# Re-timing of the row-maximum reduction, its three-part split and transpose, and two ScalarE evacuations inside the pipelined attention step

A Trainium2 kernel in raw Bass, reviewed for correctness before it was run.

## The reference

~~~python
import numpy as np
import jax
import jax.numpy as jnp
def _softmax(x, axis=-1):
    return jax.nn.softmax(x, axis=axis)
def _gelu(x):
    return jax.nn.gelu(x, approximate=True)
def _silu(x):
    return jax.nn.silu(x)
def _sigmoid(x):
    return jax.nn.sigmoid(x)
def _layernorm(x, axis=-1, eps=1e-05):
    m = jnp.mean(x, axis=axis, keepdims=True)
    v = jnp.var(x, axis=axis, keepdims=True)
    return (x - m) / jnp.sqrt(v + eps)
def _scatter_add(tgt, idx, src, axis=0):
    return tgt.at[idx].add(src)
def _segment_sum(src, seg, n):
    return jax.ops.segment_sum(src, seg, n)
kernel_name = 'mk_adaln_d1_jaxref_r8_ed8d82'
def setup_inputs(seed: int=0):
    np.random.seed(seed)
    _w = jnp.asarray
    def _L0_attn_setup():
        import math
        import jax, jax.numpy as jnp
        import numpy as np
        B, T, E, H = (2, 256, 256, 16)
        D = E // H
        def _alibi_slopes(n):
            start = 2.0 ** (-2.0 ** (-(math.log2(n) - 3)))
            return np.array([start * start ** i for i in range(n)], dtype=np.float32)
        key = jax.random.key(seed)
        ks = jax.random.split(key, 5)
        w_scale = 0.02
        return {'x': jax.random.normal(ks[0], (B, T, E), dtype=jnp.float32), 'Wq': jax.random.normal(ks[1], (E, E), dtype=jnp.float32) * w_scale, 'bq': jnp.zeros((E,), jnp.float32), 'Wk': jax.random.normal(ks[2], (E, E), dtype=jnp.float32) * w_scale, 'bk': jnp.zeros((E,), jnp.float32), 'Wv': jax.random.normal(ks[3], (E, E), dtype=jnp.float32) * w_scale, 'bv': jnp.zeros((E,), jnp.float32), 'Wo': jax.random.normal(ks[4], (E, E), dtype=jnp.float32) * w_scale, 'bo': jnp.zeros((E,), jnp.float32), 'slopes': jnp.asarray(_alibi_slopes(H))}
    _L0_attn_in = _L0_attn_setup()
    def _L0_ffn_setup():
        import jax, jax.numpy as jnp
        import numpy as np
        TOP_K = 4
        NUM_EXPERTS = 16
        key = jax.random.key(seed)
        ks = jax.random.split(key, 6)
        B, S, H, I, E = (2, 128, 256, 224, NUM_EXPERTS)
        return {'x': jax.random.normal(ks[0], (B, S, H), dtype=jnp.float32), 'router_w': jax.random.normal(ks[1], (E, H), dtype=jnp.float32) * 0.02, 'expert_bias': jnp.zeros((E,), dtype=jnp.float32), 'gate_proj': jax.random.normal(ks[2], (E, H, I), dtype=jnp.float32) * 0.02, 'up_proj': jax.random.normal(ks[3], (E, H, I), dtype=jnp.float32) * 0.02, 'down_proj': jax.random.normal(ks[4], (E, I, H), dtype=jnp.float32) * 0.02}
    _L0_ffn_in = _L0_ffn_setup()
    _L0_c = _w((lambda *s: np.random.randn(*s).astype(np.float32) * 0.05)(1, 256))
    _L0_wmod = _w((lambda *s: np.random.randn(*s).astype(np.float32) * 0.05)(256, 6 * 256) * 256 ** (-0.5))
    _d = {'L0_attn_x': _L0_attn_in['x'], 'L0_attn_Wq': _L0_attn_in['Wq'], 'L0_attn_bq': _L0_attn_in['bq'], 'L0_attn_Wk': _L0_attn_in['Wk'], 'L0_attn_bk': _L0_attn_in['bk'], 'L0_attn_Wv': _L0_attn_in['Wv'], 'L0_attn_bv': _L0_attn_in['bv'], 'L0_attn_Wo': _L0_attn_in['Wo'], 'L0_attn_bo': _L0_attn_in['bo'], 'L0_attn_slopes': _L0_attn_in['slopes'], 'L0_ffn_router_w': _L0_ffn_in['router_w'], 'L0_ffn_expert_bias': _L0_ffn_in['expert_bias'], 'L0_ffn_gate_proj': _L0_ffn_in['gate_proj'], 'L0_ffn_up_proj': _L0_ffn_in['up_proj'], 'L0_ffn_down_proj': _L0_ffn_in['down_proj'], 'L0_c': _L0_c, 'L0_wmod': _L0_wmod}
    _x0 = _d['L0_attn_x']
    _d['L0_attn_x'] = jax.random.normal(jax.random.fold_in(jax.random.key(seed), 1), (1, 1024, 256), dtype=_x0.dtype)
    del _x0
    return _d
def reference(L0_attn_x, L0_attn_Wq, L0_attn_bq, L0_attn_Wk, L0_attn_bk, L0_attn_Wv, L0_attn_bv, L0_attn_Wo, L0_attn_bo, L0_attn_slopes, L0_ffn_router_w, L0_ffn_expert_bias, L0_ffn_gate_proj, L0_ffn_up_proj, L0_ffn_down_proj, L0_c, L0_wmod):
    def _L0_attn_ref(x, Wq, bq, Wk, bk, Wv, bv, Wo, bo, slopes):
        import math
        import jax, jax.numpy as jnp
        import numpy as np
        B, T, E, H = (2, 256, 256, 16)
        D = E // H
        def _alibi_slopes(n):
            start = 2.0 ** (-2.0 ** (-(math.log2(n) - 3)))
            return np.array([start * start ** i for i in range(n)], dtype=np.float32)
        b, t, e = x.shape
        h, d = (H, e // H)
        scaling = d ** (-0.5)
        q = (jnp.einsum('bte,fe->btf', x, Wq) + bq) * scaling
        k = jnp.einsum('bte,fe->btf', x, Wk) + bk
        v = jnp.einsum('bte,fe->btf', x, Wv) + bv
        q = q.reshape(b, t, h, d)
        k = k.reshape(b, t, h, d)
        v = v.reshape(b, t, h, d)
        scores = jnp.einsum('bihd,bjhd->bhij', q, k)
        pos = jnp.arange(t)
        alibi = -jnp.abs(pos[None, :] - pos[:, None]).astype(scores.dtype)
        scores = scores + slopes[:, None, None] * alibi
        probs = jax.nn.softmax(scores.astype(jnp.float32), axis=-1).astype(scores.dtype)
        out = jnp.einsum('bhij,bjhd->bihd', probs, v).reshape(b, t, e)
        return jnp.einsum('bte,fe->btf', out, Wo) + bo
    def _L0_ffn_ref(x, router_w, expert_bias, gate_proj, up_proj, down_proj):
        import jax, jax.numpy as jnp
        import numpy as np
        TOP_K = 4
        NUM_EXPERTS = 16
        logits = jnp.einsum('bsh,eh->bse', x, router_w) + expert_bias
        scores = jax.nn.softmax(logits, axis=-1)
        top_w, top_idx = jax.lax.top_k(scores, TOP_K)
        top_w = top_w / jnp.sum(top_w, axis=-1, keepdims=True)
        g = jnp.einsum('bsh,khe->bske', x, gate_proj)
        u = jnp.einsum('bsh,khe->bske', x, up_proj)
        act = jax.nn.silu(g) * u
        out = jnp.einsum('bske,keh->bskh', act, down_proj)
        sel = jnp.take_along_axis(out, top_idx[..., None], axis=2)
        return jnp.sum(sel * top_w[..., None], axis=2)
    x = L0_attn_x
    mod = (_silu(L0_c) @ L0_wmod).reshape(L0_c.shape[0], 6, 1, -1)
    sa, ca, ga, sb, cb, gb = (mod[:, 0], mod[:, 1], mod[:, 2], mod[:, 3], mod[:, 4], mod[:, 5])
    ga = (2 * (ga >= 0) - 1) * jnp.maximum(jnp.abs(ga), 0.25)
    gb = (2 * (gb >= 0) - 1) * jnp.maximum(jnp.abs(gb), 0.25)
    h = _layernorm(x, axis=-1) * (1 + ca) + sa
    x = x + ga * _L0_attn_ref(h, L0_attn_Wq, L0_attn_bq, L0_attn_Wk, L0_attn_bk, L0_attn_Wv, L0_attn_bv, L0_attn_Wo, L0_attn_bo, L0_attn_slopes)
    h = _layernorm(x, axis=-1) * (1 + cb) + sb
    x = x + gb * _L0_ffn_ref(h, L0_ffn_router_w, L0_ffn_expert_bias, L0_ffn_gate_proj, L0_ffn_up_proj, L0_ffn_down_proj)
    return x
_drawn_inputs = setup_inputs
def setup_inputs(seed=0):
    import zlib
    import numpy as np
    out = dict(_drawn_inputs(seed))
    spreads = {'L0_attn_bq': (0.0, 0.8),
     'L0_attn_bk': (0.0, 0.8),
     'L0_attn_bv': (0.0, 0.8),
     'L0_attn_bo': (0.0, 0.331),
     'L0_ffn_expert_bias': (0.0, 0.8)}
    factors = {'L0_attn_Wq': 8.0,
     'L0_attn_Wk': 8.0,
     'L0_attn_Wv': 8.0,
     'L0_attn_Wo': 6.051,
     'L0_attn_slopes': 8.0,
     'L0_ffn_router_w': 8.0,
     'L0_ffn_gate_proj': 8.0,
     'L0_ffn_up_proj': 8.0,
     'L0_ffn_down_proj': 8.0}
    for name, (base, spread) in spreads.items():
        noise = np.random.default_rng([zlib.crc32(name.encode()), seed]).standard_normal(out[name].shape)
        drawn = base * np.exp(spread * noise) if base else spread * noise
        out[name] = jnp.asarray(drawn.astype(out[name].dtype))
    for name, factor in factors.items():
        out[name] = (out[name] * factor).astype(out[name].dtype)
    return out
~~~

## The kernel before

This version passed the check below.

Parts that the change does not touch are left out, as marked.

~~~python
from contextlib import ExitStack
import numpy as np
import concourse.bass as bass
from concourse import mybir
F32 = mybir.dt.float32
BF16 = mybir.dt.bfloat16
U32 = mybir.dt.uint32
I32 = mybir.dt.int32
ALU = mybir.AluOpType
ACT = mybir.ActivationFunctionType
AX_X = mybir.AxisListType.X
P = 128
T = 1024
NT = T // P
E = 256
KE = E // P
H = 16
D = E // H
VW = D + 1
CH = 512
NCH = T // CH
TC = CH // P
LN_EPS = 1e-5
GATE_MIN = 0.25
HT = P // D
Q_PARTS = (0, 0, 1, 0, 1, 2)
K_PARTS = (0, 1, 0, 2, 1, 0)
R_QK = 6 * D
R_AL = 6 * TC
R_M = 3
R_ALL = R_QK + R_AL + R_M
W_DIST = T + (NT - 1) * P
DIST0 = (NT - 1) * P
SLOTS = 4
NX = 16
TOPK = 4
INTER = 224
IH = INTER // 2
NTAB = 48
MAX_TILES = (T * TOPK + NX * (P - 1)) // P
def host_constants():
# ... lines 42 to 50 left out
    t = np.arange(T)
    rows = [((t // P) % TC == k) * 1.0 for k in range(TC)]
    qrows = np.stack(rows * 3 + [r * (t % P) for r in rows] * 3)
    merge = np.zeros((P, NCH * VW), np.float32)
    for g in range(4):
# ... lines 56 to 74 left out
def adaln_block(nc, a, out):
    with ExitStack() as ctx:
        def sb(name, shape, dt=F32):
            return ctx.enter_context(nc.sbuf_tensor(name, shape, dt))
        def sem(name):
            return ctx.enter_context(nc.semaphore(name))
        def dram(name, shape, dt):
            return nc.dram_tensor(name, shape, dt, kind="Internal").ap()
# ... lines 83 to 150 left out
        junk = sb("junk", [P, 2, CH], BF16)
        mx = sb("mx", [P, 2, NT, NCH])
        negm = sb("negm", [P, 2, NT])
        m_rest = sb("m_rest", [P, NT])
        m_part = sb("m_part", [P, 2, R_M, NT], BF16)
# ... lines 156 to 206 left out
        ps = ctx.enter_context(nc.psum_tensor("ps", [P, 8, CH], F32))
# ... lines 208 to 242 left out
        max_ready = sem("max_ready")
        max_used = sem("max_used")
        negm_done = sem("negm_done")
        mT_ready = sem("mT_ready")
        m_chain = sem("m_chain")
# ... lines 248 to 302 left out
        N_GROUPS = 22
# ... lines 304 to 313 left out
        def is0(i):
            return isinstance(i, int) and i == 0
        def steps(eng, step):
            for c in (-2, -1, 0):
# ... lines 318 to 331 left out
        def kind(i, c):
            if isinstance(i, int):
                h = 4 * i + c
                return h + 2 < H, 0 <= h + 1 < H, h >= 0, h >= 1
            return True, True, True, True
        @block.sync
        def _(sp):
# ... lines 339 to 357 left out
            def store_qk(f):
                for w, (rows, parts) in enumerate(((q_rows, Q_PARTS), (k_rows, K_PARTS))):
                    sp.wait_ge(qk_split, 4 * f + 2 * w + 2)
                    for g, part in enumerate(parts):
                        sp.dma_start(rows[HT * f:HT * f + HT, D * g:D * g + D, :],
                                     qk_part[:, w, f, part, :]).then_inc(qk_stored[f], 16)
            def load_head(i, c):
# ... lines 365 to 374 left out
            def step(i, c):
                _, rows, _, _ = kind(i, c)
                if not isinstance(i, int) or 2 <= 4 * i + c + 3 < H:
                    if not isinstance(i, int) or 4 * i + c >= 1:
                        sp.wait_ge(st_ready, at(i, c, k=NT))
                    load_head(i, c + 3)
                if rows:
                    g = c + 1
                    sp.wait_ge(m_evac, at(i, g) + 1)
                    sp.dma_start(m_rows[at(i, g)].rearrange("r i x -> (r i) x"), m_row[:]).then_inc(m_stored, 16)
                    sp.wait_ge(m_stored, at(i, g, k=16) + 16)
                    sp.dma_start(q_st[R_QK + R_AL:R_ALL, g % SLOTS, :],
                                 m_rows[at(i, g)].rearrange("r i x -> r (i x)")).then_inc(m_in, 16)
                if is0(i) and c == -1:
                    store_qk(1)
                    sp.wait_ge(qk_stored[1], 16 * 12)
            steps(sp, step)
            for hf in range(NCH):
                sp.wait_ge(xn_done, TC * hf + TC)
                sp.dma_start(xn_rows.rearrange("(t p) e -> p t e", p=P)[:, TC * hf:TC * hf + TC, :],
                             xn[:, TC * hf:TC * hf + TC, :]).then_inc(xn_stored, 16)
            for s in range(4):
                sp.wait_ge(scattered[s], 16 * len(range(s, MAX_TILES, 4)))
            for t in range(NT):
                s = t % 6
                if t >= 6:
                    sp.wait_ge(acc_done, t - 6 + 1)
                sp.dma_start(z_sb[s], z_rows.rearrange("(j t p) e -> p t j e", p=P, j=TOPK)[:, t]).then_inc(z_in[s], 16)
            for t in range(NT):
                sp.wait_ge(acc_done, t + 1)
                sp.dma_start(out[P * t:P * t + P, :], x_sb[:, t, :]).then_inc(out_stored, 16)
            sp.wait_ge(out_stored, 16 * NT)
        @block.scalar
        def _(act):
            act.dma_start(cond[:], a["c"].rearrange("o (k p) -> p (o k)", p=P), allow_slow_non_contiguous=True).then_inc(cond_in, 16)
            act.dma_start(wmod[:], a["wmod"].rearrange("(k p) m -> p k m", p=P)).then_inc(wmod_in, 16)
            for n, b in enumerate(("bq", "bk")):
                act.dma_start(qk_bias[:, n, :], a[b].rearrange("(k p) -> p k", p=P), allow_slow_non_contiguous=True).then_inc(consts_in, 16)
            act.dma_start(v_bias[:], on_partitions(a["bv"], P)).then_inc(consts_in, 16)
            act.dma_start(o_bias[:], on_partitions(a["bo"], P)).then_inc(consts_in, 16)
            act.dma_start(merge[:], a["merge"]).then_inc(consts_in, 16)
            act.dma_start(x_bias[:], on_partitions(a["expert_bias"], P)).then_inc(late_in, 16)
            act.dma_start(triangle[:].rearrange("p a b -> p (a b)"), a["triangle"].bitcast(BF16)).then_inc(late_in, 16)
            act.dma_start(route[:], a["route"]).then_inc(late_in, 16)
            act.wait_ge(cond_in, 16)
            act.activation(cond_silu[:], cond[:], ACT.Silu).then_inc(silu_done, 1)
            act.wait_ge(var_done, 1)
            act.activation(std[:], std[:], ACT.Sqrt).then_inc(std_done, 1)
            act.wait_ge(mod_done, 1)
            for g in range(4):
                ch, k = g // KE, g % KE
                act.wait_ge(pe_group, XT0 + g + 1)
                act.activation(hT[:, k, CH * ch:CH * ch + CH], ps[:, (XT0 + g) % 8, :], ACT.Identity,
                               bias=modc[:, 0, k:k + 1], scale=modc[:, 1, k:k + 1]).then_inc(act_evac, 1)
            act.wait_ge(consts_in, 16 * 5)
            act.wait_ge(q_bias_done, 1)
            n = 0
            for g0, w, f in ((Q0, 0, 0), (K0, 1, 0), (Q1, 0, 1), (K1, 1, 1)):
                for ch in range(NCH):
                    g = g0 + ch
                    act.wait_ge(pe_group, g + 1)
                    if n:
                        act.wait_ge(qk_split, n)
                    bias = q_bias_s[:, f:f + 1] if w == 0 else qk_bias[:, 1, f:f + 1]
                    act.activation(qk_f[:], ps[:, g % 8, :], ACT.Identity, bias=bias,
                                   scale=D ** -0.5 if w == 0 else 1.0).then_inc(act_evac, 1)
                    n += 1
            def step(i, c):
                _, rows, probabilities, output = kind(i, c)
                for j in range(NT):
                    if probabilities:
                        first = is0(i) and c == 0
                        act.wait_ge(st_ready, at(i, c, k=NT) + j + 1)
                        if not first or j >= 4:
                            act.wait_ge(pv_done, at(i, c, k=4) + (j - 4) // 2 + 1)
                        act.activation(probs[:, j % 4, :], ps_st[j % 2].rearrange("p b n -> p (b n)"),
                                       ACT.Exp).then_inc(exp_done, 1)
                    if output and j == 2:
                        evac_o(i, c - 1)
                    if rows and j == 2:
                        evac_rows(i, c + 1)
            def evac_o(i, c):
                act.wait_ge(pv_done, at(i, c, k=4) + 4)
                if not (is0(i) and c == 0):
                    act.wait_ge(ot_ready, at(i, c) + 1)
                act.copy(o_sb[:], ps_o).then_inc(o_evac, 1)
            def evac_rows(i, g):
                act.wait_ge(mT_ready, at(i, g) + 1)
                if not (is0(i) and g == 0):
                    act.wait_ge(m_stored, at(i, g, k=16))
                act.copy(m_row[:], ps_misc[0:R_M * NT, 256:256 + P]).then_inc(m_evac, 1)
            steps(act, step)
            evac_o(3, 3)
            for t in range(NT):
                act.wait_ge(attT_ready, t + 1)
                if t >= 2:
                    act.wait_ge(y1_ready, t - 1)
                act.copy(attT[:, t % 2], ps[:, t % 2, 0:E].rearrange("p (k n) -> p k n", k=KE)).then_inc(attT_evac, 1)
                if t % TC == TC - 1:
                    hf = t // TC
                    act.wait_ge(var2_done, hf + 1)
                    act.activation(std[:, TC * hf:TC * hf + TC], std[:, TC * hf:TC * hf + TC], ACT.Sqrt).then_inc(std2_done, 1)
            for g in range(4):
                hf, k = g // KE, g % KE
                act.wait_ge(xnT_ready, g + 1)
                act.activation(hT[:, k, CH * hf:CH * hf + CH], ps[:, 4 + g, :], ACT.Identity,
                               bias=modc[:, 3, k:k + 1], scale=modc[:, 4, k:k + 1]).then_inc(xnT_evac, 1)
            act.wait_ge(top_shift, 1)
            act.activation(top_e, top_w, ACT.Exp).then_inc(top_exp, 1)
            def tile(i, c):
                k = 4 * i + c if isinstance(i, int) else None
                if k is None or 0 <= k < MAX_TILES:
                    act.wait_ge(gu_ready, at(i, c) + 1)
                    if k is None or k >= 2:
                        act.wait_ge(hid_done, at(i, c) - 1)
                    act.activation(silu[:, c % 2, :], ps[:, 2 + c % 2, 0:INTER], ACT.Silu).then_inc(silu2_done, 1)
                if k is None or 0 <= k - 1 < MAX_TILES:
                    act.wait_ge(hidT_ready, at(i, c - 1) + 1)
                    if k is None or k - 1 >= 2:
                        act.wait_ge(y_ready, at(i, c - 1) - 1)
                    act.copy(hidT[0:IH, (c - 1) % 2], ps[0:IH, 4 + (c - 1) % 2, 0:2 * P].rearrange("p (a n) -> p a n", a=2)).then_inc(hidT_evac, 1)
                if k is None or k + 1 < MAX_TILES:
                    act.wait_ge(xgT_ready, at(i, c + 1) + 1)
                    if k is None or k + 1 >= 2:
                        act.wait_ge(gu_ready, at(i, c + 1) - 1)
                    act.activation(xT[:, (c + 1) % 2, 0, :], ps[:, 0, 0:P], ACT.Identity,
                                   bias=modc[:, 3, 0:1], scale=modc[:, 4, 0:1]).then_inc(xT_act, 1)
            tiles(act, tile, -1, MAX_TILES + 1)
        @block.gpsimd
        def _(pool):
            pool.memset(v_st[:], 0.0).then_inc(v_init, 1)
            pool.wait_ge(v_init, 1)
            pool.memset(v_st[:, :, :, D:D + 1], 1.0).then_inc(v_init, 1)
            def make_bias(i, c):
                s = c % 2
                first = isinstance(i, int) and 4 * i + c < 2
                if not first:
                    pool.wait_ge(bias_done, at(i, c, k=2) - 2)
                pool.tensor_copy(slope_now[:, s, :], slopes[:, bass.ds(at(i, c), 1)]).then_inc(slope_cp, 1)
                pool.wait_ge(slope_cp, at(i, c) + 1)
                if not first:
                    pool.wait_ge(max_used, at(i, c - 1, k=16))
                settle(pool)
                pool.tensor_scalar(bias_t[:, s, :], dist[:], slope_now[:, s, :], None, ALU.mult).then_inc(bias_done, 1)
                if not isinstance(i, int) or 4 * i + c >= SLOTS:
                    pool.wait_ge(st_ready, at(i, c - 3, k=NT))
                settle(pool)
# ... lines 522 to 536 left out
            def step(i, c):
                static = isinstance(i, int)
                h = 4 * i + c if static else None
                if static and h == 0:
                    for f in range(KE):
                        pool.wait_ge(qk_stored[f], 16 * 12)
# ... lines 543 to 547 left out
                if not static or h + 3 < H:
                    make_bias(i, c + 3)
                if is0(i) and c == -1:
                    pool.wait_ge(v_init, 2)
                    pool.wait_ge(v_done, 4)
# ... lines 553 to 583 left out
        def _(dve):
# ... lines 585 to 610 left out
            dve.wait_ge(pe_group, MODC + 1)
            dve.tensor_copy(modc[:].rearrange("p m k -> p (m k)"), ps[:, MODC, 0:6 * KE]).then_inc(dve_evac, 1)
            dve.wait_ge(dve_evac, MODC + 1)
            dve.tensor_copy(rwT[:].rearrange("p k n -> p (k n)"), ps[:, MODC, 32:32 + KE * NX]).then_inc(wo_done, 1)
            for m in (1, 4):
                last = dve.tensor_scalar(modc[:, m, :], modc[:, m, :], 1.0, None, ALU.add)
            last.then_inc(mod_done, 1)
            dve.wait_ge(pe_group, GATE + 1)
            link(dve.tensor_copy(gates[:].rearrange("p g e -> p (g e)"), ps[:, GATE, :]))
            link(dve.tensor_scalar(gsign[:], gates[:], 0.0, 2.0, ALU.is_ge, ALU.mult))
            dve.wait_ge(dve_chain, chain[0])
            dve.tensor_scalar(gsign[:], gsign[:], -1.0, None, ALU.add).then_inc(dve_evac, 1)
            dve.wait_ge(dve_evac, GATE + 1)
            link(dve.scalar_tensor_tensor(out=gates[:], in0=gates[:], scalar=-1.0, in1=gates[:],
                                          op0=ALU.mult, op1=ALU.max))
            link(dve.scalar_tensor_tensor(out=gates[:], in0=gates[:], scalar=GATE_MIN, in1=gsign[:],
                                          op0=ALU.max, op1=ALU.mult))
            dve.tensor_copy(ident_b[:], ident[:])
            dve.wait_ge(consts_in, 16 * 5)
            dve.tensor_tensor(wo_sb[:], wT[:, 3], gates[:, 0:1, :].broadcast_to([P, KE, E]), ALU.mult).then_inc(wo_done, 1)
            link(dve.tensor_tensor(o_bias[:], o_bias[:], gates[:, 0, :], ALU.mult))
            dve.tensor_scalar(q_bias_s[:], qk_bias[:, 0, :], D ** -0.5, None, ALU.mult).then_inc(q_bias_done, 1)
            def split(parts, full, rest):
                link(dve.tensor_copy(parts[0], full))
                link(dve.tensor_tensor(rest, full, parts[0], ALU.subtract))
                link(dve.tensor_copy(parts[1], rest))
                return dve.tensor_tensor(parts[2], rest, parts[1], ALU.subtract)
            dve.wait_ge(al_in, 16 * 3)
            link(dve.tensor_scalar(al_key[:], al_key[:], slope_hc[:, 0:1], None, ALU.mult))
            spare = attn[:].rearrange("p c t e -> p (c t e)")[:, 0:T]
            link(split([al_part[:, g, :] for g in range(3)], al_key[:], spare))
            link(dve.tensor_scalar(al_sign[:], al_sign[:], slope_hc[:, 0:1], None, ALU.mult))
            link(dve.tensor_copy(al_key[:].rearrange("p (j n) -> p j n", n=P),
                                 al_sign[:].unsqueeze(2).broadcast_to([P, NT, P])))
            split([al_part[:, 3 + g, :] for g in range(3)], al_key[:], spare).then_inc(al_done, 1)
            def split_qk(n, w, f, ch):
                dve.wait_ge(act_evac, 4 + n + 1)
                part = [qk_part[:, w, f, g, CH * ch:CH * ch + CH] for g in range(3)]
                split(part, qk_f[:], qk_r[:]).then_inc(qk_split, 1)
                dve.wait_ge(qk_split, n + 1)
            for n in range(4):
                split_qk(n, n // 2, 0, n % 2)
            for g in range(4):
                dve.wait_ge(pe_group, V0 + g + 1)
                dve.tensor_tensor(v_all[:, 2 * g:2 * g + 2, :],
                                  ps[:, (V0 + g) % 8, :].rearrange("p (t e) -> p t e", t=2),
                                  v_bias[:].unsqueeze(1).broadcast_to([P, 2, E]), ALU.add).then_inc(dve_evac, 1)
            dve.wait_ge(dve_evac, count(N_GROUPS - 1, "dve"))
            dve.tensor_copy(rsum[0:1, 0, 0:1], v_all[0:1, 0, 0:1]).then_inc(v_done, 4)
            for n in range(4, 8):
                split_qk(n, (n - 4) // 2, 1, n % 2)
            dve.tensor_tensor(x_sb[:], x_sb[:], o_bias[:].unsqueeze(1).broadcast_to([P, NT, E]), ALU.add).then_inc(xg_done, 1)
            def step(i, c):
                maxima, rows, _, output = kind(i, c)
                g = c + 2
                for q in range(NT):
                    if maxima:
                        if q == 0:
                            dve.wait_ge(bias_done, at(i, g, k=2) + 1)
                        for half in range(NCH):
                            n = 2 * q + half
                            dve.wait_ge(max_ready, at(i, g, k=16) + n + 1)
                            settle(dve)
                            off = DIST0 + CH * half - P * q
                            dve.tensor_tensor_reduce(
                                junk[:, half, :], ps_max[half], bias_t[:, g % 2, off:off + CH], 1.0, -3.0e38,
                                ALU.add, ALU.max, mx[:, g % 2, q, half:half + 1]).then_inc(max_used, 1)
                            if rows and n < 4:
                                split_rows(i, c + 1, n)
                    elif rows and q == 0:
                        for n in range(4):
                            split_rows(i, c + 1, n)
                    if output and q == 6:
                        normalise(i, c - 1)
                if maxima:
                    dve.wait_ge(max_used, at(i, g, k=16) + 16)
                    dve.tensor_reduce(negm[:, g % 2, :], mx[:, g % 2], AX_X, ALU.max, negate=True).then_inc(negm_done, 1)
            def split_rows(i, g, n):
                full, rest, part = negm[:, g % 2, :], m_rest[:], m_part[:, g % 2]
                if n == 0:
                    dve.wait_ge(negm_done, at(i, g) + 1)
                    settle(dve)
                else:
                    dve.wait_ge(m_chain, at(i, g, k=4) + n)
                (dve.tensor_copy(part[:, 0, :], full) if n == 0 else
                 dve.tensor_tensor(rest, full, part[:, 0, :], ALU.subtract) if n == 1 else
                 dve.tensor_copy(part[:, 1, :], rest) if n == 2 else
                 dve.tensor_tensor(part[:, 2, :], rest, part[:, 1, :], ALU.subtract)).then_inc(m_chain, 1)
            def normalise(i, c):
                dve.wait_ge(ot_ready, at(i, c) + 2)
                if not (is0(i) and c == 0):
                    dve.wait_ge(ot_used, at(i, c) + 1)
                dve.reciprocal(rsum[:], ps_ot[:, :, :, D]).then_inc(ot_recip, 1)
                dve.wait_ge(ot_recip, at(i, c) + 1)
                dve.tensor_tensor(attn[:, :, :, bass.ds(at(i, c, k=D), D)].rearrange("p c t d -> p t c d"),
                                  ps_ot[:, :, :, 0:D], rsum[:].unsqueeze(3).broadcast_to([P, TC, NCH, D]),
                                  ALU.mult).then_inc(ot_used, 1)
            steps(dve, step)
            normalise(3, 3)
            for t in range(NT):
                hf = t // TC
                dve.wait_ge(y1_ready, t + 1)
                dve.wait_ge(xg_done, 1)
                dve.tensor_tensor(x_sb[:, t, :], ps[:, 2 + t % 2, 0:E], x_sb[:, t, :], ALU.add).then_inc(x2_done, 1)
                dve.wait_ge(x2_done, t + 1)
                last = dve.bn_stats(stats[:, t, :], x_sb[:, t, :])
                if t % TC == TC - 1:
                    link(last)
                    for n in range(TC * hf, TC * hf + TC):
                        last = dve.bn_aggr(mv[:, n, :], stats[:, n, :])
                    link(last)
                    dve.tensor_scalar(std[:, TC * hf:TC * hf + TC], mv[:, TC * hf:TC * hf + TC, 1], LN_EPS, None,
                                      ALU.add).then_inc(var2_done, 1)
                    dve.wait_ge(std2_done, hf + 1)
                    link(dve.reciprocal(rstd[:, TC * hf:TC * hf + TC], std[:, TC * hf:TC * hf + TC]))
                    for n in range(TC * hf, TC * hf + TC):
                        dve.tensor_scalar(xn[:, n, :], x_sb[:, n, :], mv[:, n, 0:1], rstd[:, n:n + 1],
                                          ALU.subtract, ALU.mult).then_inc(xn_done, 1)
            dve.wait_ge(late_in, 16 * 4)
            for hf in range(NCH):
                dve.wait_ge(logits_ready, hf + 1)
                link(dve.tensor_tensor(logits[:, TC * hf:TC * hf + TC, :],
                                       ps[:, hf, 0:TC * NX].rearrange("p (t x) -> p t x", t=TC),
                                       x_bias[:].unsqueeze(1).broadcast_to([P, TC, NX]), ALU.add))
                for t in range(TC * hf, TC * hf + TC):
                    last = dve.max(top8[:, t, :], logits[:, t, :])
                link(last)
                for t in range(TC * hf, TC * hf + TC):
                    last = dve.max_index(top8_i[:, t, :], top8[:, t, :], logits[:, t, :])
            link(last)
            col = [0]
            def consts(n):
                col[0] += n
                return route[:, col[0] - n:col[0]]
            c_experts, c_sizes, c_tiles, c_slots, c_rows = (consts(n) for n in (NX, NT, NTAB, P, NT * TOPK))
            link(dve.tensor_copy(top_i, top8_i[:, :, 0:TOPK]))
            link(dve.tensor_tensor(hot, top_i.unsqueeze(3).broadcast_to([P, NT, TOPK, NX]),
                                   c_experts.unsqueeze(1).unsqueeze(1).broadcast_to([P, NT, TOPK, NX]), ALU.is_equal))
            link(dve.tensor_reduce(before, hot.rearrange("p t j x -> p t x j"), AX_X, ALU.add))
            dve.tensor_copy(mask, before).then_inc(mask_done, 1)
            dve.tensor_tensor(top_w, top8[:, :, 0:TOPK], top8[:, :, 0:1].broadcast_to([P, NT, TOPK]),
                              ALU.subtract).then_inc(top_shift, 1)
            dve.wait_ge(top_exp, 1)
            link(dve.tensor_reduce(top_s, top_e, AX_X, ALU.add))
            link(dve.reciprocal(top_s, top_s))
            dve.tensor_tensor(top_w, top_e, top_s.unsqueeze(2).broadcast_to([P, NT, TOPK]), ALU.mult)
            dve.wait_ge(before_ready, 1)
            counts = ps[:, 3, 0:NX]
            link(dve.tensor_tensor(over, counts.unsqueeze(2).broadcast_to([P, NX, NT]),
                                   c_sizes.unsqueeze(1).broadcast_to([P, NX, NT]), ALU.is_gt))
            link(dve.tensor_reduce(n_tiles, over, AX_X, ALU.add))
            dve.memset(starts, 1.0)
            link(dve.tensor_copy(before, ps[:, 2, 0:P].rearrange("p (t x) -> p t x", t=NT)))
# ... lines 764 to 767 left out
            link(dve.tensor_tensor(hot_a, hot, before.unsqueeze(2).broadcast_to([P, NT, TOPK, NX]), ALU.mult))
            link(dve.tensor_reduce(pos, hot_a, AX_X, ALU.add))
            link(dve.tensor_copy(pos_i, pos))
            dve.tensor_scalar(hi_i, pos_i, 7, None, ALU.logical_shift_right)
# ... lines 772 to 781 left out
            link(dve.tensor_tensor(ended.rearrange("p (k x) -> p k x", k=NTAB), ends[0:1].unsqueeze(1).broadcast_to([1, NTAB, NX]),
                                   c_tiles[0:1].unsqueeze(2).broadcast_to([1, NTAB, NX]), ALU.is_le))
            link(dve.tensor_reduce(exp_f, ended.rearrange("p (k x) -> p k x", k=NTAB), AX_X, ALU.add))
            link(dve.tensor_scalar(exp_f, exp_f, float(NX - 1), None, ALU.min))
            link(dve.tensor_copy(exp_i, exp_f))
# ... lines 787 to 823 left out
        def _(pe):
# ... lines 825 to 834 left out
                        last = pe.transpose(b[:, k * E + f * P:k * E + f * P + P],
                                            w_raw[:, w, f, k * P:k * P + P], ident[:])
                last.then_inc(pe_group, 1)
            pe.wait_ge(wmod_in, 16)
            pe.wait_ge(silu_done, 1)
            b = group(MODC)
            for m in range(6 * KE):
                for k in range(KE):
                    last = pe.matmul(b[:, m:m + 1], wmod[:, k, m * P:m * P + P], cond_silu[:, k:k + 1],
                                     start=(k == 0), stop=(k == KE - 1))
            pe.wait_ge(late_in, 16 * 4)
            for k in range(KE):
                last = pe.transpose(b[:, 32 + k * NX:32 + k * NX + NX], rw_raw[:, k * P:k * P + P], ident[0:NX, 0:NX])
            last.then_inc(pe_group, 1)
            pe.wait_ge(bc_done, 1)
            b = group(GATE)
            for n, m in enumerate((2, 5)):
                for k in range(KE):
                    last = pe.matmul(b[:, n * E:n * E + E], cond_bc[:, k, :], wmod[:, k, m * E:m * E + E],
                                     start=(k == 0), stop=(k == KE - 1))
            last.then_inc(pe_group, 1)
            for g in range(4):
                ch, k = g // KE, g % KE
                pe.wait_ge(xh_done, TC * ch + TC)
                b = group(XT0 + g)
                for t in range(TC):
                    last = pe.transpose(b[:, t * P:t * P + P], xh[:, TC * ch + t, k * P:k * P + P], ident[:])
                last.then_inc(pe_group, 1)
            pe.wait_ge(dve_evac, 4)
            def project_t(g0, w, f):
                for ch in range(NCH):
                    pe.wait_ge(act_evac, 2 * ch + 2)
                    b = group(g0 + ch)
                    for k in range(KE):
                        last = pe.matmul(b, wT[:, w, k, f * P:f * P + P], hT[:, k, CH * ch:CH * ch + CH],
                                         start=(k == 0), stop=(k == KE - 1))
                    last.then_inc(pe_group, 1)
            project_t(Q0, 0, 0)
            project_t(K0, 1, 0)
            for g in range(4):
                b = group(V0 + g)
                for n in range(2):
                    t = 2 * g + n
                    for k in range(KE):
                        last = pe.matmul(b[:, n * E:n * E + E], hT[:, k, t * P:t * P + P], wT[:, 2, k, :],
                                         start=(k == 0), stop=(k == KE - 1))
                last.then_inc(pe_group, 1)
            project_t(Q1, 0, 1)
            project_t(K1, 1, 1)
            pe.wait_ge(act_evac, count(N_GROUPS - 1, "act"))
            pe.wait_ge(dve_evac, count(N_GROUPS - 1, "dve"))
            pe.wait_ge(rows_in, 16 * 3 * SLOTS)
            def step(i, c):
                maxima, rows, probabilities, output = kind(i, c)
                for j in range(NT):
                    if maxima:
                        scores(i, c + 2, j, 0)
                    if probabilities:
                        scores_t(i, c, j)
                    if maxima:
                        scores(i, c + 2, j, 1)
                    if probabilities:
                        own_tile(i, c, j)
                        if j % 2 == 1 and j >= 3:
                            sum_pv(i, c, (j - 3) // 2)
                    if output and j == 1:
                        sum_pv(i, c - 1, 3)
                    if rows and j == 1:
                        rows_t(i, c + 1)
                    if output and j == 5:
                        merge_o(i, c - 1)
            def loaded(i, c):
                pe.wait_ge(st_in[c % SLOTS], 80 * (i + c // SLOTS) + 80)
            def scores(i, c, q, half):
                s = c % SLOTS
                if q == 0 and half == 0:
                    loaded(i, c)
                n = 2 * q + half
                if n >= 2 or not (is0(i) and c == 0):
                    pe.wait_ge(max_used, at(i, c, k=16) + n - 1)
                pe.matmul(ps_max[half], q_st[0:R_QK, s, q * P:q * P + P],
                          k_st[0:R_QK, 0, s, CH * half:CH * half + CH], start=True, stop=True).then_inc(max_ready, 1)
            def scores_t(i, c, j):
                s = c % SLOTS
                if j == 0:
                    pe.wait_ge(m_in, at(i, c, k=16) + 16)
                    pe.wait_ge(bias_done, at(i, c, k=2) + 2)
                if j >= 2 or not (is0(i) and c == 0):
                    pe.wait_ge(exp_done, at(i, c, k=NT) + j - 1)
                for ch in range(NCH):
                    pe.matmul(ps_st[j % 2][:, ch, :], k_st[0:R_ALL, ch, s, j * P:j * P + P],
                              q_st[0:R_ALL, s, CH * ch:CH * ch + CH], start=True, stop=j // TC != ch)
            def own_tile(i, c, j):
                t = j % TC
                pe.matmul(ps_st[j % 2][:, j // TC, t * P:t * P + P], ident[:], bias_d[:, c % SLOTS, :],
                          start=False, stop=True).then_inc(st_ready, 1)
            def sum_pv(i, c, pair):
                if pair == 0:
                    pe.wait_ge(v_staged, at(i, c) + 1)
                    if not (is0(i) and c == 0):
                        pe.wait_ge(o_evac, at(i, c))
                pe.wait_ge(exp_done, at(i, c, k=NT) + 2 * pair + 2)
                for n in range(2):
                    j = 2 * pair + n
                    for ch in range(NCH):
                        r = 32 * (2 * n + ch)
                        last = pe.matmul(ps_o[r:r + 32], v_st[:, c % 2, j, :], probs[:, j % 4, CH * ch:CH * ch + CH],
                                         start=(pair == 0), stop=(pair == 3))
                last.then_inc(pv_done, 1)
            def rows_t(i, g):
                pe.wait_ge(m_chain, at(i, g, k=4) + 4)
                if not (is0(i) and g < 2):
                    pe.wait_ge(ot_used, at(i, g) - 1)
                pe.matmul(ps_misc[0:R_M * NT, 256:256 + P], m_part[:, g % 2].rearrange("p r i -> p (r i)"), ident_b[:],
                          start=True, stop=True).then_inc(mT_ready, 1)
            def merge_o(i, c):
                pe.wait_ge(o_evac, at(i, c) + 1)
                if not (is0(i) and c == 0):
                    pe.wait_ge(ot_used, at(i, c) + 1)
                nr = c + 2
                if not (isinstance(i, int) and 4 * i + nr >= H):
                    pe.wait_ge(m_evac, at(i, nr) + 1)
                for t in range(TC):
                    last = pe.matmul(ps_ot[:, t].rearrange("p c d -> p (c d)"), o_sb[:, t * P:t * P + P], merge[:],
                                     start=True, stop=True)
                last.then_inc(ot_ready, 1)
            pe.wait_ge(consts_in, 16 * 5)
            pe.sem_inc(ot_ready, 1)
            steps(pe, step)
            sum_pv(3, 3, 3)
            merge_o(3, 3)
            pe.wait_ge(wo_done, 2)
            for t in range(NT + 1):
                if t < NT:
                    pe.wait_ge(ot_used, H + 1)
# ... lines 970 to 998 left out
            for n in range(1, NT):
                pe.matmul(ps[:, 2, n * NX:P], triangle[:, 1, :], flat_mask[:, 0:P - n * NX], start=(n == 1), stop=False,
                          skip_group_check=True)
            pe.matmul(ps[:, 2, 0:P], triangle[:, 0, :], flat_mask, start=False, stop=True, skip_group_check=True)
            for n in range(NT):
                last = pe.matmul(ps[:, 3, 0:NX], triangle[:, 1, :], mask[:, n, :], start=(n == 0), stop=(n == NT - 1))
# ... lines 1005 to 1054 left out
_INPUTS = {"x": "L0_attn_x", "Wq": "L0_attn_Wq", "Wk": "L0_attn_Wk", "Wv": "L0_attn_Wv", "Wo": "L0_attn_Wo",
# ... lines 1056 to 1059 left out
def kernel(**inputs):
# ... lines 1061 to 1066 left out
    aps = {n: nc.dram_tensor(f"in_{n}", v.shape, mybir.dt.from_np(v.dtype), kind="ExternalInput").ap()
           for n, v in arrays.items()}
    out = nc.dram_tensor("out_0", (T, E), F32, kind="ExternalOutput").ap()
# ... lines 1070 to 1073 left out
~~~

## The change

The attention loop is a software pipeline over heads: step h computes maxima for head h+2, prepares the max rows of head h+1, runs the exponentials of head h and finishes head h-1. The change moves the final maximum reduction from the end of a VectorE step to just after the first score block of the next step, so VectorE need not stop for its own last accumulator output. The splits shift by one block, and the row transpose and its evacuation move to j == 3 and j == 4. The evacuation of the previous head's output moves up to j == 1, so that TensorE can start the next P·V sum earlier.

~~~diff
--- before.py
+++ after.py
@@ -448,11 +448,11 @@
                         if not first or j >= 4:
                             act.wait_ge(pv_done, at(i, c, k=4) + (j - 4) // 2 + 1)
                         act.activation(probs[:, j % 4, :], ps_st[j % 2].rearrange("p b n -> p (b n)"),
                                        ACT.Exp).then_inc(exp_done, 1)
-                    if output and j == 2:
+                    if output and j == 1:
                         evac_o(i, c - 1)
-                    if rows and j == 2:
+                    if rows and j == 4:
                         evac_rows(i, c + 1)
             def evac_o(i, c):
                 act.wait_ge(pv_done, at(i, c, k=4) + 4)
                 if not (is0(i) and c == 0):
@@ -674,18 +674,21 @@
                             off = DIST0 + CH * half - P * q
                             dve.tensor_tensor_reduce(
                                 junk[:, half, :], ps_max[half], bias_t[:, g % 2, off:off + CH], 1.0, -3.0e38,
                                 ALU.add, ALU.max, mx[:, g % 2, q, half:half + 1]).then_inc(max_used, 1)
-                            if rows and n < 4:
-                                split_rows(i, c + 1, n)
+                            if rows and n == 0:
+                                total_max(i, c + 1)
+                            elif rows and n < 5:
+                                split_rows(i, c + 1, n - 1)
                     elif rows and q == 0:
+                        total_max(i, c + 1)
                         for n in range(4):
                             split_rows(i, c + 1, n)
                     if output and q == 6:
                         normalise(i, c - 1)
-                if maxima:
-                    dve.wait_ge(max_used, at(i, g, k=16) + 16)
-                    dve.tensor_reduce(negm[:, g % 2, :], mx[:, g % 2], AX_X, ALU.max, negate=True).then_inc(negm_done, 1)
+            def total_max(i, g):
+                dve.wait_ge(max_used, at(i, g, k=16) + 16)
+                dve.tensor_reduce(negm[:, g % 2, :], mx[:, g % 2], AX_X, ALU.max, negate=True).then_inc(negm_done, 1)
             def split_rows(i, g, n):
                 full, rest, part = negm[:, g % 2, :], m_rest[:], m_part[:, g % 2]
                 if n == 0:
                     dve.wait_ge(negm_done, at(i, g) + 1)
@@ -898,9 +901,9 @@
                         if j % 2 == 1 and j >= 3:
                             sum_pv(i, c, (j - 3) // 2)
                     if output and j == 1:
                         sum_pv(i, c - 1, 3)
-                    if rows and j == 1:
+                    if rows and j == 3:
                         rows_t(i, c + 1)
                     if output and j == 5:
                         merge_o(i, c - 1)
             def loaded(i, c):
~~~

## The check

The check is the build for the chip, then a run in the instruction-level simulator with its race detector on. The run must end, and the outputs must be finite and agree with the reference within bounds. The ways it can end:

A. it passes
B. a data race: two accesses to the same memory (SBUF, PSUM or DRAM) that nothing orders, a PSUM bank conflict among them
C. a semaphore race: a wait that different increments can meet, or an increment or clear that is not ordered with a wait and can change what the wait sees
D. deadlock or hang: instructions wait on each other for ever, whether the build finds the cycle, the simulator stops, or the run times out
E. NaN or inf turns up in an output or on the way
F. wrong values: finite, but they differ from the reference by more than the check allows
G. a read of memory that was never written or still holds another tile's data, or an access out of bounds
H. the build refuses the kernel: no space, an operand or instruction that the hardware rules do not allow, or a check of the builder such as low-precision accumulation
I. the chip stops the program with an error

## The review, before the run

Notation: step h = 4i + c. Maxima are for head h+2, rows for h+1, probabilities for h and output for h-1.

**Coverage of `total_max`.** The old code reduced heads 0..15 in steps -2..13. The new code calls `total_max(i, c + 1)` wherever `rows` holds, which is steps -1..14 and again heads 0..15. Step 14 has no maxima and takes `elif rows and q == 0`, which now includes the call. `negm_done` still rises once per head, so `at(i, g) + 1` remains right.

**`mx`.** In step h, `total_max` reads `mx[(h+1)%2]` while blocks of head h+2 write `mx[h%2]`; these are disjoint.
- RAW: `wait_ge(max_used, at(i, g, k=16) + 16)` is 16(h+2). All 16 blocks of head h+1 are then counted, and only VectorE increments this semaphore. Having one block of head h+2 already counted does no harm.
- WAR: head h+3 overwrites the slot in step h+1. By then `split_rows(…, 0)` has waited for `negm_done`, so the read is finished.

**`negm`, `m_rest`, `m_part`.** `negm[(h+1)%2]` was last read by split 1 of head h-1, which split 2's `m_chain` wait closes. Splits 0..3 now follow blocks n = 1..4, still four `m_chain` increments per head. `m_part[(h+1)%2]` was last read by `rows_t(h-1)` in step h-2. VectorE has since waited on `max_ready` from later matmuls of the same TensorE stream. In step 14, the waits of step 13 serve for `rows_t(13)`.

**The bank of `ps_misc`.** This place deserves the least trust, because its declaration is not shown. Two `ps_max` banks, four for `ps_st` and one for `ps_o` leave one bank for both `ps_ot` and the rows at columns 256..383. The Trainium skill's PSUM page says different engines touching one bank and quadrant collide even at disjoint columns, so the order must hold per bank.
- `rows_t(h+1)` waits `ot_used >= h`. `normalise(h-2)` is the one that reaches h, judging by its own wait of c+1 and the final wait of H+1.
- `evac_rows(h+1)` waits `mT_ready >= h+2`.
- `merge_o(h-1)` at j == 5 waits `m_evac >= h+2`, which is that evacuation.
- `normalise(h-1)` waits `ot_ready >= h+1`, which is that merge.
- `rows_t(h+2)` waits `ot_used >= h+1`.

The chain is closed. Moving `rows_t` from j == 1 to j == 3 keeps it before the merge. It now sits inside the open `sum_pv(h)` accumulation group, but that group fills a different bank, so `start=True` clears none of its bits.

**`ps_o` and `o_sb`.** `evac_o(h-1)` at j == 1 waits `pv_done >= 4h`, the increment of `sum_pv(h-1, 3)`, and `ot_ready >= h`, which is `merge_o(h-2)` having read `o_sb`. `sum_pv(h, 0)` waits `o_evac >= h` before overwriting `ps_o`.

**Deadlock.**
- TensorE reaches `sum_pv(h-1, 3)` at j == 1 needing only exponentials of head h-1, so ScalarE's earlier wait is met.
- `rows_t` at j == 3 needs split 3, hence block n = 4, whose matmul is issued at TensorE j == 2.
- Score blocks 6 and 7 at j == 3 need blocks 4 and 5 consumed, and VectorE's splits in between wait only on VectorE.
- ScalarE j == 4 needs `own_tile` 4 and `sum_pv(h, 0)`, then `rows_t`; all precede `merge_o` at j == 5.
- TensorE before that merge needs only exponentials up to j == 3. ScalarE therefore gets to `evac_rows`.
- `normalise` at q == 6 needs the merge at j == 5, and blocks 12 and 13 come at j == 6.

**Edges.** In step -1 there are no exponentials, but the ScalarE j loop still reaches `evac_rows(0)` at j == 4. In step 0 there is no output. Step 14 evacuates head 15, and the merge of head 13 waits for it. Step 15 has no rows, and `merge_o(14)` skips the `m_evac` wait.

**DMA of the max rows.** `m_row` is reused only after `m_stored >= 16g`. `m_in` for head h+1 now arrives later in step h, but TensorE still waits for it at the start of step h+1. That costs time at most.

**Build and numerics.** `total_max` is defined before `steps(dve, step)` runs. Shapes and dtypes are unchanged, and the arithmetic is the same. It has no `settle`, but the old code had none at this reduction either.

Chances: A 0.90, B 0.035, C 0.015, D 0.025, E 0.005, F 0.01, G 0.005, H 0.004, I 0.001.

Forecast: A

## The result

The version passed the check.

## An earlier try

An earlier version of this change deadlocked:

~~~text
DeadlockException: Deadlock detected!
simulate(): machine quiescent with 36 timeline(s) still parked — deadlock:
  core 0 I-116: parked on SemWait { wait: SyncWait { sync_type: semaphore, id: 140, ant_name: Some("m_evac"), wait_mode: sem_ge_imm, wait_value: Some(1), wait_reg: None }, receive_overhead_ns: 0 }
  core 0 I-1842: parked on SemWait { wait: SyncWait { sync_type: semaphore, id: 135, ant_name: Some("max_ready"), wait_mode: sem_ge_imm, wait_value: Some(21), wait_reg: None }, receive_overhead_ns: 11 }
  core 0 I-3163: parked on DeviceAcquire { device: Engine { engine: PE, component: WAIT_STAGE }, role: OTHER, parts: DeviceParts { mask: 65535, mode: 0 } }
  core 0 I-3163: parked on SemWait { wait: SyncWait { sync_type: semaphore, id: 139, ant_name: Some("m_chain"), wait_mode: sem_ge_imm, wait_value: Some(4), wait_reg: None }, receive_overhead_ns: 29 }
  core 0 I-3165: parked on DeviceAcquire { device: Engine { engine: PE, component: WAIT_STAGE }, role: OTHER, parts: DeviceParts { mask: 65535, mode: 0 } }
  core 0 I-3167: parked on DeviceAcquire { device: Engine { engine: PE, component: WAIT_STAGE }, role: OTHER, parts: DeviceParts { mask: 65535, mode: 0 } }
[cut]
~~~

From that version to this one:

~~~diff
--- before.py
+++ after.py
@@ -445,19 +445,19 @@
                     if probabilities:
                         first = is0(i) and c == 0
                         act.wait_ge(st_ready, at(i, c, k=NT) + j + 1)
                         if not first or j >= 4:
                             act.wait_ge(pv_done, at(i, c, k=4) + (j - 4) // 2 + 1)
                         act.activation(probs[:, j % 4, :], ps_st[j % 2].rearrange("p b n -> p (b n)"),
                                        ACT.Exp).then_inc(exp_done, 1)
                     if output and j == 1:
                         evac_o(i, c - 1)
-                    if rows and j == 2:
+                    if rows and j == 4:
                         evac_rows(i, c + 1)
             def evac_o(i, c):
                 act.wait_ge(pv_done, at(i, c, k=4) + 4)
                 if not (is0(i) and c == 0):
                     act.wait_ge(ot_ready, at(i, c) + 1)
                 act.copy(o_sb[:], ps_o).then_inc(o_evac, 1)
             def evac_rows(i, g):
                 act.wait_ge(mT_ready, at(i, g) + 1)
                 if not (is0(i) and g == 0):
@@ -896,19 +896,19 @@
                         scores_t(i, c, j)
                     if maxima:
                         scores(i, c + 2, j, 1)
                     if probabilities:
                         own_tile(i, c, j)
                         if j % 2 == 1 and j >= 3:
                             sum_pv(i, c, (j - 3) // 2)
                     if output and j == 1:
                         sum_pv(i, c - 1, 3)
-                    if rows and j == 1:
+                    if rows and j == 3:
                         rows_t(i, c + 1)
                     if output and j == 5:
                         merge_o(i, c - 1)
             def loaded(i, c):
                 pe.wait_ge(st_in[c % SLOTS], 80 * (i + c // SLOTS) + 80)
             def scores(i, c, q, half):
                 s = c % SLOTS
                 if q == 0 and half == 0:
                     loaded(i, c)
~~~

## Which parts matter

Each of these was run through the same check:

- the change without its part at lines 452 to 454 (from `if output and j == 2:`) of the kernel before: passed the check
- the change without its part at lines 678 to 681 (from `if rows and n < 4:`) of the kernel before: deadlocked ("DeadlockException: Deadlock detected! / simulate(): machine quiescent with 39 timeline(s) still parked — deadlock: /   core 0 I-116: parked on SemWait { wait: SyncWait { sync_type: semaphore, id: 140, ant_name: Some("m_evac"), wait_mode: sem_ge_imm, wait_value: Some(1), wait_reg: None }, receive_overhead_ns: 0 }")

## Why

The change moves one producer later on VectorE and its consumer later on TensorE. What keeps it alive is the position of each wait in the code order of its own engine.

**`rows_t` against the score blocks.** In a step with maxima, split 3 follows `elif rows and n < 5:` with n = 4, so VectorE reaches it only after block 4 of the next head. TensorE issues block n = 2q + half, so block 4 is `scores(i, c + 2, j, 0)` at j == 2. `rows_t` waits `pe.wait_ge(m_chain, at(i, g, k=4) + 4)`, which includes split 3. Under `if rows and j == 3:` it stands after block 4, so the matmul that VectorE needs before split 3 is not behind this wait.

The earlier try decides this place. It already had the later splits but kept `rows_t` at j == 1, where only blocks 0 to 3 had been issued. VectorE was parked on `max_ready` at 21. That is 16·1 + 4 + 1, block 4 of head 1, in step -1. TensorE was parked on `m_chain` at 4, the splits of head 0. In code order the matmul that VectorE needed came after the wait TensorE stood in, and the split that TensorE needed came after the wait VectorE stood in. The `m_evac` wait for 1 follows from that cycle. By count j == 2 would also be late enough (not run).

**The calls to `total_max`.** Without the VectorE part at lines 678 to 681 the kernel deadlocked. On reading, that build loses both calls while the reduction at the end of the step is still gone. `negm_done` then never rises and split 0 waits for ever. The one line printed for it shows only `m_evac`, so this is inferred.

**`mx`.** In a step with maxima, the reduction now stands after block 0 of head h+2, which writes its own maximum. It still reads the right values because `mx[:, g % 2]` keeps the two heads apart, and because `dve.wait_ge(max_used, at(i, g, k=16) + 16)` counts all 16 blocks of head h+1. With a single slot, one column would already hold the other head's value (not run).

**The ScalarE evacuations.** The change without lines 452 to 454, with both evacuations at j == 2, passed. Their move is therefore not needed to pass the check. `evac_rows` at j == 2 needs `rows_t` at TensorE j == 3, and all that TensorE needs from ScalarE in that step to get that far is exponentials 0 and 1 and, for `sum_pv(h, 0)`, `evac_o(h-1)`, which stands before `evac_rows` in the code.

There is an upper limit. `merge_o` at j == 5 waits `m_evac`, and exponential 6 needs `own_tile` 6, which TensorE issues after that merge. `evac_rows` at j == 6 would close a cycle in any step that has both rows and an output (not run). In the same way `rows_t` must stay ahead of `merge_o`.

**The row area of `ps_misc`.** `rows_t(h+1)` overwrites what `evac_rows(h)` read. TensorE has already waited `pe.wait_ge(m_in, at(i, c, k=16) + 16)` at j == 0, and that DMA follows `m_stored`, which follows `m_evac`. This also covers steps 0 and 1, where no earlier merge has waited for `m_evac`. Against `ps_ot`, the `ot_used`, `m_evac` and `ot_ready` waits order the rows and the merge in turn.

**Not settled.** The declarations of `ps_misc`, `ps_ot` and `ps_o` are left out, so their banks are inferred. No run separates `evac_o` from `evac_rows`, and no run shows whether the new timing is faster.

## On a chip

The Trainium skill's PSUM page says that two engines touching one bank and quadrant at once raise an error even at disjoint columns, so on a chip the rows and `ps_ot`, if they share a bank as inferred, rely on the semaphore chain above; the race detector found nothing there, but no chip run is shown. The skill's VectorE perf-modes page says program order alone does not make a same-engine read-after-write safe; `total_max` has its `max_used` wait and the splits have `negm_done` and `m_chain`.

## The review in hindsight

The forecast was right. The step that decided it was "`rows_t` at j == 3 needs split 3, hence block n = 4, whose matmul is issued at TensorE j == 2." That is exactly the relation the earlier try broke with `rows_t` at j == 1.

Two things were weaker. The review named the bank of `ps_misc` as the place deserving least trust, while the narrow spot was this TensorE and VectorE order. It did not say that j == 1 would have deadlocked or how much margin j == 3 leaves.

Its bank argument also closed the reuse of the row area through the merge, yet it noted that step 0 has no output and so no merge. The `m_in` wait in `scores_t` closes that step and step 1, whose `rows_t` comes before the first merge, and the review named it only as a matter of time.

## What to carry to other kernels

When work on one engine is moved a few blocks later, count which block of the other engine's stream it now follows, and check that every wait on its result stands after the issue of that block in that stream. One block was enough here: the splits went from blocks 0 to 3 to blocks 1 to 4, and the transpose at j == 1 then deadlocked. When a step is turned into a function, check that each branch that needs its semaphore calls it.
